# A change to a kernel

A Trainium2 kernel in raw Bass for eight cores. Each change is traced through the code before it is run; then its result is given, and at the end why.

## The inputs

From the reference program:

~~~python
kernel_name = 'mk_sandwich_d1_jaxref_1024_8283ee'
def setup_inputs(seed: int = 0):
    np.random.seed(seed)
    _w = jnp.asarray
    def _L0_attn_setup():
        import jax, jax.numpy as jnp
        import numpy as np
        D_MODEL = 1024
        N_HEADS = 16
        HEAD_DIM = 64
        WINDOW = 512
        ROPE_BASE = 10000.0
        def _rope_tables(L, hd, dtype):
            inv_freq = 1.0 / ROPE_BASE ** (jnp.arange(0, hd, 2, dtype=jnp.float32) / hd)
            freqs = jnp.arange(L, dtype=jnp.float32)[:, None] * inv_freq[None, :]
            cos = jnp.repeat(jnp.cos(freqs), 2, axis=-1).astype(dtype)
            sin = jnp.repeat(jnp.sin(freqs), 2, axis=-1).astype(dtype)
            return (cos, sin)
        def _rotate_half(x):
            x1 = x[..., ::2]
            x2 = x[..., 1::2]
            return jnp.stack((-x2, x1), axis=-1).reshape(x.shape)
        key = jax.random.key(seed)
        k1, k2, k3 = jax.random.split(key, 3)
        x = jax.random.normal(k1, (1, 4096, D_MODEL), jnp.float32)
        w_qkv = jax.random.normal(k2, (D_MODEL, 3 * D_MODEL), jnp.float32) * 0.02
        w_out = jax.random.normal(k3, (D_MODEL, D_MODEL), jnp.float32) * 0.02
        return {'x': x, 'w_qkv': w_qkv, 'w_out': w_out}
    _L0_attn_in = _L0_attn_setup()
    def _L0_ffn_setup():
        import jax, jax.numpy as jnp
        import numpy as np
        DIM = 1024
        def _reference_tuple_inner(x, W_r, W_k, W_v, mu_r, mu_k):
            B, T, C = x.shape
            x_prev = jnp.concatenate([jnp.zeros((B, 1, C), x.dtype), x[:, :-1, :]], axis=1)
            xr = mu_r * x + (1.0 - mu_r) * x_prev
            xk = mu_k * x + (1.0 - mu_k) * x_prev
            r = jax.nn.sigmoid(jnp.einsum('btc,dc->btd', xr, W_r))
            k = jnp.einsum('btc,dc->btd', xk, W_k)
            k_act = jnp.square(jax.nn.relu(k))
            out = r * jnp.einsum('btc,dc->btd', k_act, W_v)
            new_state = x[:, -1, :]
            return (out, new_state)
        key = jax.random.key(seed)
        ks = jax.random.split(key, 6)
        B, T, C = (8, 2048, DIM)
        x = jax.random.normal(ks[0], (B, T, C), dtype=jnp.float32)
        s = 1.0 / np.sqrt(C)
        W_r = jax.random.uniform(ks[1], (C, C), jnp.float32, -s, s)
        W_k = jax.random.uniform(ks[2], (C, C), jnp.float32, -s, s)
        W_v = jax.random.uniform(ks[3], (C, C), jnp.float32, -s, s)
        mu_r = jax.random.uniform(ks[4], (C,), jnp.float32)
        mu_k = jax.random.uniform(ks[5], (C,), jnp.float32)
        return {'x': x, 'W_r': W_r, 'W_k': W_k, 'W_v': W_v, 'mu_r': mu_r, 'mu_k': mu_k}
    _L0_ffn_in = _L0_ffn_setup()
    _d = {
        "L0_attn_x": _L0_attn_in["x"],
        "L0_attn_w_qkv": _L0_attn_in["w_qkv"],
        "L0_attn_w_out": _L0_attn_in["w_out"],
        "L0_ffn_W_r": _L0_ffn_in["W_r"],
        "L0_ffn_W_k": _L0_ffn_in["W_k"],
        "L0_ffn_W_v": _L0_ffn_in["W_v"],
        "L0_ffn_mu_r": _L0_ffn_in["mu_r"],
        "L0_ffn_mu_k": _L0_ffn_in["mu_k"],
    }
    _x0 = _d["L0_attn_x"]
    _d["L0_attn_x"] = jax.random.normal(jax.random.fold_in(jax.random.key(seed), 1), (4, 4096, 1024), dtype=_x0.dtype)
    del _x0
    return _d
~~~

## The kernel

This version passes the check below. Parts that the changes do not touch are left out, as marked.

~~~python
import numpy as np
import ml_dtypes
import concourse.bass as bass
import concourse.mybir as mybir
from concourse.bass_utils import run_bass_kernel_spmd
from contextlib import ExitStack
F32 = mybir.dt.float32
BF16 = mybir.dt.bfloat16
AF = mybir.ActivationFunctionType
ALU = mybir.AluOpType
AX = mybir.AxisListType
bfloat16 = ml_dtypes.bfloat16
D = 1024
NH = 16
HD = 64
EXT = 2560
NT = 20
QT0 = 3
NQ = NT - QT0
OUT_T = 2048
MASKV = -1e30
EPS = 1e-5
R = 6
XR = 5
RV = 6
PR = 4
TS = 16
SEMS = (
# ... lines 29 to 31 left out
    "mv1", "rstd1", "xln", "mm", "free0", "free1", "free2", "free3", "free4", "free5", "free6", "free7", "nat",
    "sc", "mx", "ex", "pt0", "pt1", "pt2", "pt3", "av", "oev",
    "mv2", "rstd2", "nb2", "t1n", "x2",
    "ld0", "ld1", "ld2", "ld3", "ld4", "mix0", "res0", "res1", "res2", "res3", "res4", "res5", "mv3", "rstd3", "xl2", "dif", "mix", "relu", "sig", "mv4", "rstd4", "nb4", "t2", "ob", "obv", "nbv", "store0", "store1", "store2", "store3", "store4", "store5",
)
MM_SLOT = {"x": -2, "k0": 1, "k1": 2, "q0": 3, "kt": 5, "q1": 6, "v0": 8, "qt": 9, "v1": 11, "ot": 40,
           "w0": 44, "w1": 47}
STEP_SLOT = {"xload": -17, "tabload": -21, "stats1": -8, "rstd1": -7, "norm1": -6, "stats2a": 46,
             "stats2b": 48, "rstd2": 48, "nb2": 49, "apply2": 51, "add2": 52, "spill": 54}
HEAD_SLOT = {
# ... lines 42 to 52 left out
KG = 27
QG = 37
V0_SLOT = {"0": 59, "1": 60, "2": 62, "3": 64}
S_OFF = 12
EX_LAG = 2
PT_LAG = 3
AV_LAG = 9
OEV_LAG = 10
# ... lines 61 to 64 left out
UNITS = [("fk", 0), ("fk", 1), ("fk", 2), ("fk", 3), ("fk", 4), ("fk", 5), ("fk", 6), ("fk", 7), ("fr", 0), ("fr", 1),
         ("fr", 2), ("fr", 3), ("fv", 0), ("fv", 1), ("fr", 4), ("fr", 5), ("fv", 2), ("fv", 3), ("fr", 6),
         ("fr", 7), ("fv", 4), ("fv", 5), ("fv", 6), ("fv", 7)]
EARLY_SLOT = {"stats3": 54, "rstd3": 56, "norm3": 58, "tx": 60}
MASK_OFF = 7
ITEM0 = {1: 320, 2: 345, 3: 369}
ITEM_STEP = {1: 3, 2: 2, 3: 3}
ITEM_SLOT = {"ld": -6, "stats3": -1, "rstd3": -1, "norm3": 1, "tx": 3}
MIX_START = {1: 337, 2: 358, 3: 382}
MIX_STEP = {1: 3, 2: 3, 3: 3}
DIF0 = 182
DIF_STEP = 16
POOL_STEP = 3
DIF_LEAD = 3
OUT_LAG = {"ff": 2, "rstd4": 2, "nb4": 3, "t2": 3, "ob": 5, "store": 12, "res": 0}
WF_SLOT = {"wfk": 305, "wfr": 316, "wfv": 327}
WF_STEP = 2
CAST0 = 80
CAST_STEP = 8
FULL_SLOT = 334
SPLIT = 640
HEAD_END = 59
N_FIRST = -30
def slot_table():
    table = {}
# ... lines 90 to 107 left out
        sup, o = divmod(i - 1, 4)
        for what, off in ITEM_SLOT.items():
            table[(what, ITEM0[sup] + ITEM_STEP[sup] * o + off)] = i
    for c in range(8):
        for sup in range(1, 4):
            n = MIX_START[sup] + MIX_STEP[sup] * c // 2
            table[("mix", n)] = 8 * sup + c
            table[("dif", n - DIF_LEAD)] = 8 * sup + c
        table[("dif", DIF0 + DIF_STEP * c)] = c
        for step in range(4):
            table[("pmix", DIF0 + DIF_STEP * c + POOL_STEP * (step + 1))] = 4 * c + step
    for sup in range(4):
# ... lines 120 to 138 left out
AT = slot_table()
N_LAST = max(max(n for what, n in AT), TS * (NT - 1) + S_OFF + 15 + max(AV_LAG, OEV_LAG)) + 1
def tile_at(n, what):
    return AT.get((what, n))
HEAD_USES = {}
MM_ORDER = ("x", "k0", "k1", "q0", "kt", "q1", "vc", "v0", "qt", "v1", "ot", "w0", "w1", "tx", "fk", "fr", "fv")
def mm_units():
    table, uses, open_uses, count = {}, {}, {}, 0
# ... lines 147 to 172 left out
MMI = mm_units()
def rope_units():
    table = {}
    for n in range(N_FIRST, N_LAST):
        for i, kind in enumerate(("k0", "k1", "q0", "q1")):
            t = tile_at(n, kind)
            if t is not None:
                table[(t, i)] = len(table)
    return table
ROPE = rope_units()
def mm_no(kind, t):
    return MMI[(kind, t)][0] + 1
def pair_no(t, p):
    return (t - QT0) * 8 + p
def head_at(n, lag):
    t, h = divmod(n - lag - S_OFF, TS)
    return (t, h) if QT0 <= t < NT else None
def head_no(t, h):
    return (t - QT0) * 16 + h
def group_no(t, g):
    return (t - QT0) * 2 + g
def rope_no(t, i):
    return ROPE[(t, i)]
def build_nc():
    nc = bass.Bass("TRN2", target_bir_lowering=False)
    d_x = nc.dram_tensor("x_ext", [EXT, D], F32, kind="ExternalInput").ap()
    d_wqkv = nc.dram_tensor("wqkv", [D, 3 * D], F32, kind="ExternalInput").ap()
    d_wout = nc.dram_tensor("wout", [D, D], F32, kind="ExternalInput").ap()
    d_wr = nc.dram_tensor("wr", [D, D], F32, kind="ExternalInput").ap()
    d_wk = nc.dram_tensor("wk", [D, D], F32, kind="ExternalInput").ap()
    d_wv = nc.dram_tensor("wv", [D, D], F32, kind="ExternalInput").ap()
    d_tabs = nc.dram_tensor("tabs", [128, EXT], F32, kind="ExternalInput").ap()
    d_mus = nc.dram_tensor("mus", [128, 16], F32, kind="ExternalInput").ap()
    d_consts = nc.dram_tensor("consts", [128, 8], F32, kind="ExternalInput").ap()
    d_ident = nc.dram_tensor("ident", [128, 128], BF16, kind="ExternalInput").ap()
    d_mq = nc.dram_tensor("mq", [128, 5 * 640], BF16, kind="ExternalInput").ap()
    d_out = nc.dram_tensor("out", [OUT_T, D], F32, kind="ExternalOutput").ap()
    d_wff = nc.dram_tensor("wff", [3, D, D], BF16, kind="Internal").ap()
    d_spill = nc.dram_tensor("x2spill", [NQ * 128, D], F32, kind="Internal").ap()
    es = ExitStack()
    S = {n: es.enter_context(nc.semaphore(n)) for n in SEMS}
# ... lines 214 to 220 left out
    with es:
        consts = es.enter_context(nc.sbuf_tensor("sb_consts", [128, 8], F32))
        mus = es.enter_context(nc.sbuf_tensor("sb_mus", [128, 16], F32))
        ident = es.enter_context(nc.sbuf_tensor("sb_ident", [128, 128], BF16))
        wbig = es.enter_context(nc.sbuf_tensor("wbig", [128, 24 * 1024], BF16))
        CE = consts[:, 2:3]
        CH = consts[:, 3:4]
        def wslice(base, c, lo, n):
            return wbig[:, base * 8192 + c * 1024 + lo:base * 8192 + c * 1024 + lo + n]
        with ExitStack() as p1:
            def sb(name, shape, dt):
                return p1.enter_context(nc.sbuf_tensor(name, shape, dt))
# ... lines 233 to 241 left out
            x2T = sb("x2T", [128, 2 * 8 * 520], BF16)
# ... lines 243 to 246 left out
            PT = sb("PT", [128, PR * 1280], BF16)
# ... lines 248 to 254 left out
            st1 = sb("st1", [128, 32], F32)
            st2 = sb("st2", [128, 32], F32)
            st3 = sb("st3", [128, 32], F32)
            st4 = sb("st4", [128, 32], F32)
            PS = p1.enter_context(nc.psum_tensor("PS", [128, 4096], F32))
# ... lines 260 to 272 left out
            xr_half = (xr0[:, 0:4096], PT[:, 0:4096])
            x2_home = (0, 0, 4160, 0)
            mixf = xl2a.ap().bitcast(F32)
            ffb = sneg[:, 0:2048]
            kTf = kT.ap().bitcast(F32)
            rb = qEO.ap().bitcast(F32)
            vf = v_nat.ap().bitcast(F32)
            def mm_col(kind, t):
                return MMI[(kind, t)][1] * 512
            def empty_sem(kind, t):
                return S["free%d" % MMI[(kind, t)][1]]
            def empty_cnt(kind, t):
                return MMI[(kind, t)][2] + 1
            def wait_bank(pe, kind, t):
                bank, uses = MMI[(kind, t)][1:]
                if uses > 0:
                    pe.wait_ge(S["free%d" % bank], uses)
                if bank < 4 and uses == HEAD_USES.get(bank, 0):
                    pe.wait_ge(S["mx"], NQ * 16)
            def wait_head(pe, bank):
                if HEAD_USES.get(bank, 0) > 0:
                    pe.wait_ge(S["free%d" % bank], HEAD_USES[bank])
            def xsem(t):
                return S[("x0", "x1", "x2r", "x3", "x4")[t % XR]]
            def ptsem(pr):
                return S["pt%d" % (pr % PR)]
            def tabsem(t):
                return S["tab%d" % (t % 4)]
            def spsem(t):
                return S["spA"] if t % 2 == 0 else S["spB"]
            def odd_even_cnt(t, first):
                return 16 * ((t - first) // 2 + 1)
            def x_tile(t):
                return xb[:, (t % XR) * 1024:(t % XR) * 1024 + 1024]
            def xlt_part(t, lo, n):
                if t < 2:
                    return t1h[:, t * 1024 + lo:t * 1024 + lo + n]
                if t < 4:
                    return (onat if t == 2 else oTs)[:, lo:lo + n]
                return xlt[:, (t % 2) * 1024 + lo:(t % 2) * 1024 + lo + n]
            def stat(tab, t, k, n):
                return tab[:, (t % 2) * 16 + k:(t % 2) * 16 + k + n]
# ... lines 315 to 328 left out
            def x2_tile(i):
                if i < 5:
                    return x_tile(i + QT0)
                if i < 9:
                    home = (tmpAB, tmpAB, xb, xb)[i - 5]
                    j = (i - 5) % 2
                else:
                    j = (i - 9) % 3 - 1
                    home = xb if j < 0 else tmpAB
                    j = 2 if j < 0 else j
                return home[:, j * 1024:(j + 1) * 1024]
            def xl2_part(i, lo, n):
                if i < 5:
                    return xl2a[:, lo:lo + n]
                return kqnat[:, (i % 2) * 1024 + lo:(i % 2) * 1024 + lo + n]
            def res_tile(g):
                return (kTf if g % 6 < 3 else vf)[:, (g % 3) * 1024:(g % 3) * 1024 + 1024]
            def stat2(tab, i, k, n):
                return tab[:, (i % 2) * 16 + k:(i % 2) * 16 + k + n]
            def spilled(eng, i):
                eng.wait_ge(spsem(i + QT0), odd_even_cnt(i + QT0, QT0))
            def sync_program(sync):
                for dst, src in ((consts, d_consts), (ident, d_ident), (mus, d_mus)):
                    sync.dma_start(out=dst[:], in_=src).then_inc(S["setup"], 16)
                for n in range(N_FIRST, N_LAST):
# ... lines 354 to 421 left out
                    g = tile_at(n, "res")
# ... lines 423 to 433 left out
                    if g is not None:
                        if g == 15:
                            sync.wait_ge(S["obv"], 1)
                            sync.dma_start(out=d_out[g * 128:(g + 1) * 128, 0:SPLIT],
                                           in_=res_tile(g)[:, 0:SPLIT]).then_inc(S["store3"], 16)
                        lo = SPLIT if g == 15 else 0
                        sync.wait_ge(S["ob"], g + 1)
                        sync.dma_start(out=d_out[g * 128:(g + 1) * 128, lo:1024], in_=res_tile(g)[:, lo:1024]).then_inc(
                            S["store%d" % (g % 6)], 16)
                for g in range(10, 16):
                    sync.wait_ge(S["store%d" % (g % 6)], 16 * (g // 6 + 1) + (16 if g == 15 else 0))
            def transposes(pe, kind, t, src, base):
                col = 2 * mm_col(kind, t)
                for c in range(8):
                    last = pe.transpose(PSb[:, col + c * 128:col + (c + 1) * 128],
                                        src[:, base + c * 128:base + (c + 1) * 128], ident[:])
                last.then_inc(S["mm"], 1)
            def product(pe, kind, t, base, lo):
                col = mm_col(kind, t)
                for c in range(8):
                    last = pe.matmul(PSf[:, col:col + 512], xlt_part(t, c * 128, 128),
                                     wslice(base, c, lo, 512), start=(c == 0), stop=(c == 7))
                last.then_inc(S["mm"], 1)
            def inputs(pe, t):
                wait_bank(pe, "x", t)
                pe.wait_ge(S["xln"], t + 1)
                transposes(pe, "x", t, xln, (t % 2) * 1024)
            def partial(pe, kind, t, base, lo, cc):
                col = mm_col(kind, t)
                for c in (2 * cc, 2 * cc + 1):
                    last = pe.matmul(PSf[:, col:col + 512], xlt_part(t, c * 128, 128),
                                     wslice(base, c, lo, 512), start=(c == 0), stop=(c == 7))
                if cc == 3:
                    last.then_inc(S["mm"], 1)
            def head_keys(pe):
                for cc in range(4):
                    pe.wait_ge(S["wk%d" % cc], 16)
                    for t in range(3):
                        if cc == 0:
                            wait_bank(pe, "k0", t)
                            wait_bank(pe, "k1", t)
                            pe.wait_ge(empty_sem("x", t), empty_cnt("x", t))
                        partial(pe, "k0", t, 1, 0, cc)
                        partial(pe, "k1", t, 1, 512, cc)
                    if cc == 1:
                        inputs(pe, 3)
            def head_queries(pe):
                for cc in range(4):
                    pe.wait_ge(S["wq%d" % cc], 16)
                    if cc == 0:
                        wait_bank(pe, "q0", QT0)
                        wait_bank(pe, "q1", QT0)
                    partial(pe, "q0", QT0, 0, 0, cc)
                    partial(pe, "q1", QT0, 0, 512, cc)
            def head_values(pe, cc):
                pe.wait_ge(S["wv%d" % cc], 16)
                if cc == 0:
                    wait_bank(pe, "v0", 0)
                    wait_bank(pe, "v1", 0)
                partial(pe, "v0", 0, 2, 0, cc)
                partial(pe, "v1", 0, 2, 512, cc)
# ... lines 495 to 498 left out
                    pe.wait_ge(empty_sem("qt", t), empty_cnt("qt", t))
# ... lines 500 to 532 left out
            def tensor_program(pe):
                pe.wait_ge(S["setup"], 48)
                for n in range(N_FIRST, N_LAST):
# ... lines 536 to 562 left out
                    t = tile_at(n, "q1")
# ... lines 564 to 573 left out
                    t = tile_at(n, "qt")
# ... lines 575 to 608 left out
                    i = tile_at(n, "tx")
# ... lines 610 to 618 left out
                    if u is not None:
# ... lines 620 to 622 left out
                        if u == 0:
                            pe.wait_ge(S["mix0"], 32)
                        elif j == 0:
                            pe.wait_ge(S["mix"], sup)
                        wait_bank(pe, "fk", u)
                        col = mm_col("fk", u)
                        for c in range(8):
                            last = pe.matmul(PSf[:, col:col + 512], wslice(1, c, j * 128, 128),
                                             xk_home[sup][:, c * 512:c * 512 + 512], start=(c == 0), stop=(c == 7))
                        last.then_inc(S["mm"], 1)
                    u = tile_at(n, "fr")
                    if u is not None:
                        sup, j = divmod(u, 8)
                        o, h = divmod(j, 2)
                        if u == 0:
                            pe.wait_ge(S["wfr"], 64)
                        wait_bank(pe, "fr", u)
                        col = mm_col("fr", u)
                        for c in range(8):
                            last = pe.matmul(PSf[:, col:col + 512],
# ... lines 643 to 691 left out
            def stats3(ve, i):
                if i < 5:
                    ve.wait_ge(S["x2"], i + 1)
                else:
                    ve.wait_ge(S["ld%d" % ((i - 5) % 5)], 16 * ((i - 5) // 5 + 1))
                ve.bn_stats(stat2(st3, i, 0, 6), x2_tile(i)[:, 0:512])
                ve.bn_stats(stat2(st3, i, 6, 6), x2_tile(i)[:, 512:1024])
                ve.drain()
                ve.bn_aggr(stat2(st3, i, 12, 2), stat2(st3, i, 0, 12)).then_inc(S["mv3"], 1)
            def norm3(ve, i):
                ve.wait_ge(S["rstd3"], i + 1)
                if 1 <= i < 5:
                    ve.wait_ge(S["mm"], mm_no("tx", i - 1))
                elif i >= 7:
                    ve.wait_ge(S["mm"], mm_no("tx", i - 2))
                elif i >= 5:
                    ve.wait_ge(S["mm"], mm_no("qt", NT - 1))
                ve.tensor_scalar(xl2_part(i, 0, 1024), x2_tile(i), stat2(st3, i, 12, 1),
                                 stat2(st3, i, 14, 1), ALU.subtract, ALU.mult).then_inc(S["xl2"], 1)
            def mix_chunk(ve, u):
                sup, c = divmod(u, 8)
                cur = x2_home[sup]
                if c == 0:
                    ve.wait_ge(empty_sem("tx", 4 + 4 * sup), empty_cnt("tx", 4 + 4 * sup))
                    if sup == 1:
                        ve.wait_ge(S["av"], NQ * 8)
                        for pr in range(NQ * 8 - PR, NQ * 8):
                            ve.wait_ge(ptsem(pr), 16 * (pr // PR + 1))
                    if sup >= 2:
                        ve.wait_ge(S["mm"], mm_no("fr", (sup - 2) * 8 + 7))
                d = xr_half[sup % 2][:, c * 512:(c + 1) * 512]
                xp = bass.AP(x2T, cur + c * 520 + 7, [[8320, 128], [1, 512]])
                ve.wait_ge(S["dif"], u + 1)
                ve.scalar_tensor_tensor(xk_home[sup][:, c * 512:(c + 1) * 512], d, mus[:, 8 + c:9 + c], xp,
                                        ALU.mult, ALU.add)
                last = ve.scalar_tensor_tensor(d, d, mus[:, c:c + 1], xp, ALU.mult, ALU.add)
                if c == 7:
                    last.then_inc(S["mix"], 1)
            def difference(gp, u):
                sup, c = divmod(u, 8)
                cur = x2_home[sup]
                if c == 0:
                    gp.wait_ge(empty_sem("tx", 4 + 4 * sup), empty_cnt("tx", 4 + 4 * sup))
                    if sup == 1:
                        gp.wait_ge(S["av"], NQ * 8)
                    if sup >= 2:
                        gp.wait_ge(S["mm"], mm_no("fr", (sup - 2) * 8 + 7))
                        gp.tensor_copy(bass.AP(x2T, cur + 7, [[8320, 128], [520, 8], [1, 1]]),
                                       bass.AP(x2T, x2_home[sup - 1] + 519, [[8320, 128], [520, 8], [1, 1]]))
                        gp.drain()
                gp.tensor_tensor(xr_half[sup % 2][:, c * 512:(c + 1) * 512],
                                 bass.AP(x2T, cur + c * 520 + 8, [[8320, 128], [1, 512]]),
                                 bass.AP(x2T, cur + c * 520 + 7, [[8320, 128], [1, 512]]),
                                 ALU.subtract).then_inc(S["dif"], 1)
            def pool_mix(gp, v):
                c, step = divmod(v, 4)
                d = xr_half[0][:, c * 512:(c + 1) * 512]
                xp = bass.AP(x2T, c * 520 + 7, [[8320, 128], [1, 512]])
                if step == 0:
                    gp.wait_ge(S["dif"], c + 1)
                    if c == 0:
                        gp.wait_ge(S["mm"], mm_no("tx", 4))
                if v > 0:
                    gp.wait_ge(S["mix0"], v)
                if step == 0:
                    gp.tensor_scalar(mixf[:], d, mus[:, 8 + c:9 + c], 1.0, ALU.mult, ALU.mult).then_inc(S["mix0"], 1)
                elif step == 1:
                    gp.tensor_tensor(xk_home[0][:, c * 512:(c + 1) * 512], mixf[:], xp,
                                     ALU.add).then_inc(S["mix0"], 1)
                elif step == 2:
                    gp.tensor_scalar(mixf[:], d, mus[:, c:c + 1], 1.0, ALU.mult, ALU.mult).then_inc(S["mix0"], 1)
                else:
                    gp.tensor_tensor(d, mixf[:], xp, ALU.add).then_inc(S["mix0"], 1)
                    if c == 7:
                        gp.wait_ge(S["mix0"], 32)
                        gp.tensor_copy(bass.AP(x2T, 7, [[8320, 128], [520, 8], [1, 1]]),
                                       bass.AP(x2T, 519, [[8320, 128], [520, 8], [1, 1]])).then_inc(S["mix0"], 1)
            def ff_out(ve, u):
                g, h = divmod(u, 2)
                col = mm_col("fv", u)
                ve.wait_ge(S["mm"], mm_no("fv", u))
                ve.wait_ge(S["sig"], u + 1)
                if u == 0:
                    ve.wait_ge(S["ex"], NQ * 16)
                if h == 0 and g >= 2:
                    ve.wait_ge(S["ob"], g - 1)
                fo = (g % 2) * 1024 + h * 512
                ve.tensor_tensor(ffb[:, fo:fo + 512], PSf[:, col:col + 512],
                                 rb[:, (u % 4) * 512:(u % 4) * 512 + 512], ALU.mult).then_inc(empty_sem("fv", u), 1)
                ve.drain()
                ve.bn_stats(stat2(st4, g, 6 * h, 6), ffb[:, fo:fo + 512])
                if h == 1:
                    ve.drain()
                    ve.bn_aggr(stat2(st4, g, 12, 2), stat2(st4, g, 0, 12)).then_inc(S["mv4"], 1)
            def vector_program(ve):
                for n in range(N_FIRST, N_LAST):
# ... lines 788 to 831 left out
                    if t is not None:
                        ve.wait_ge(empty_sem("w1", t), empty_cnt("w1", t))
                        ve.bn_stats(stat(st2, t, 6, 6), t1[:, 512:1024])
                        ve.drain()
                        ve.bn_aggr(stat(st2, t, 12, 2), stat(st2, t, 0, 12)).then_inc(S["mv2"], 1)
                    i = tile_at(n, "norm3")
                    if i is not None:
                        norm3(ve, i)
                    i = tile_at(n, "stats3")
                    if i is not None:
# ... lines 842 to 845 left out
                    g = tile_at(n, "nb4")
                    if g == 15:
# ... lines 848 to 851 left out
                        ve.tensor_scalar(left, left, stat2(st4, g, 12, 1), stat2(st4, g, 14, 1),
                                         ALU.subtract, ALU.mult)
                        ve.wait_ge(S["res3"], 16 * (g // 6 + 1))
                        ve.drain()
                        ve.tensor_tensor(res_tile(g)[:, 0:SPLIT], res_tile(g)[:, 0:SPLIT], left,
                                         ALU.add).then_inc(S["obv"], 1)
                    u = tile_at(n, "mix")
                    if u is not None:
                        mix_chunk(ve, u)
            def rstd_of(sc, tab, t, done):
                sc.activation(stat(tab, t, 14, 1), stat(tab, t, 13, 1), AF.Ln, bias=CE, scale=1.0)
                sc.drain()
                sc.activation(stat(tab, t, 14, 1), stat(tab, t, 14, 1), AF.Exp, bias=0.0, scale=CH).then_inc(S[done], 1)
# ... lines 865 to 880 left out
            def x2T_out(sc, i):
                col = 2 * mm_col("tx", i)
                sc.wait_ge(S["mm"], mm_no("tx", i))
                src = PSb[:, col:col + 1024].rearrange("p (c f) -> p c f", c=8)
                if i == 0:
                    dst = bass.AP(x2T, 7, [[8320, 128], [520, 8], [1, 1]])
                    src = src[:, :, 127:128]
                else:
                    sup, o = divmod(i - 1, 4)
                    if o == 0 and sup == 1:
                        sc.wait_ge(S["mix0"], 33)
                    if o == 0 and sup == 2:
                        sc.wait_ge(S["mm"], mm_no("fk", 7))
                    if o == 0 and sup == 3:
                        sc.wait_ge(S["mix"], 1)
                        sc.wait_ge(S["dif"], 17)
                    dst = bass.AP(x2T, x2_home[sup] + 8 + o * 128, [[8320, 128], [520, 8], [1, 128]])
                sc.activation(dst, src, AF.Copy).then_inc(empty_sem("tx", i), 1)
            def kact_out(sc, u):
                sup, j = divmod(u, 8)
                col = mm_col("fk", u)
                sc.wait_ge(S["mm"], mm_no("fk", u))
                sc.activation(PSf[:, col:col + 512], PSf[:, col:col + 512], AF.Relu).then_inc(S["relu"], 1)
                sc.wait_ge(S["relu"], u + 1)
                if sup > 0 and j == 0:
                    sc.wait_ge(S["mm"], mm_no("fv", sup * 8 - 1))
                sc.activation(kaT[:, j * 512:(j + 1) * 512], PSf[:, col:col + 512],
                              AF.Square).then_inc(empty_sem("fk", u), 1)
            def sig_out(sc, u):
                col = mm_col("fr", u)
                r = rb[:, (u % 4) * 512:(u % 4) * 512 + 512]
                sc.wait_ge(S["mm"], mm_no("fr", u))
                if u == 0:
                    sc.wait_ge(S["mx"], NQ * 16)
                if u >= 4:
                    sc.wait_ge(empty_sem("fv", u - 4), empty_cnt("fv", u - 4))
                sc.activation(r, PSf[:, col:col + 512], AF.Exp, bias=0.0, scale=-1.0).then_inc(empty_sem("fr", u), 1)
                sc.drain()
                sc.activation(r, r, AF.Ln, bias=1.0, scale=1.0)
                sc.drain()
                sc.activation(r, r, AF.Exp, bias=0.0, scale=-1.0).then_inc(S["sig"], 1)
            def scalar_program(sc):
                sc.wait_ge(S["setup"], 48)
                for n in range(N_FIRST, N_LAST):
# ... lines 925 to 950 left out
                    t = tile_at(n, "qt")
# ... lines 952 to 957 left out
                                      AF.Copy).then_inc(empty_sem("qt", t), 1)
# ... lines 959 to 963 left out
                    for h, kind in enumerate(("w0", "w1")):
                        t = tile_at(n, kind)
                        if t is not None:
                            col = mm_col(kind, t)
                            sc.wait_ge(S["mm"], mm_no(kind, t))
                            if t > QT0 and h == 0:
                                sc.wait_ge(S["x2"], t - QT0)
                            sc.activation(t1[:, h * 512:h * 512 + 512], PSf[:, col:col + 512],
                                          AF.Copy).then_inc(empty_sem(kind, t), 1)
                    u = tile_at(n, "fk")
                    if u is not None:
                        kact_out(sc, u)
                    u = tile_at(n, "fr")
                    if u is not None:
                        sig_out(sc, u)
                    i = tile_at(n, "tx")
                    if i is not None:
                        x2T_out(sc, i)
                    t = tile_at(n, "rstd1")
                    if t is not None:
                        sc.wait_ge(S["mv1"], t + 1)
                        rstd_of(sc, st1, t, "rstd1")
                    t = tile_at(n, "rstd2")
                    if t is not None:
                        sc.wait_ge(S["mv2"], t - QT0 + 1)
                        rstd_of(sc, st2, t, "rstd2")
                    t = tile_at(n, "apply2")
                    if t is not None:
                        sc.wait_ge(S["nb2"], t - QT0 + 1)
                        sc.activation(t1[:], t1[:], AF.Identity, bias=stat(st2, t, 15, 1),
                                      scale=stat(st2, t, 14, 1)).then_inc(S["t1n"], 1)
                    i = tile_at(n, "rstd3")
                    if i is not None:
                        sc.wait_ge(S["mv3"], i + 1)
                        rstd_of(sc, st3, i, "rstd3")
                    g = tile_at(n, "rstd4")
                    if g is not None:
                        sc.wait_ge(S["mv4"], g + 1)
                        rstd_of(sc, st4, g, "rstd4")
                    g = tile_at(n, "t2")
                    if g is not None:
                        fo = (g % 2) * 1024 + (SPLIT if g == 15 else 0)
                        end = (g % 2) * 1024 + 1024
                        if g == 15:
                            sc.wait_ge(S["nbv"], 1)
                        else:
                            sc.wait_ge(S["nb4"], g + 1)
                        sc.activation(ffb[:, fo:end], ffb[:, fo:end], AF.Identity,
                                      bias=stat2(st4, g, 15, 1), scale=stat2(st4, g, 14, 1)).then_inc(S["t2"], 1)
            def weight_load(gp, dst, src, sem, chunks=True):
                for c in range(4):
                    gp.dma_start(out=dst[:, 2 * c:2 * c + 2, :], in_=src[:, 2 * c:2 * c + 2, :]).then_inc(
                        S[sem + str(c) if chunks else sem], 16)
            def gpsimd_program(gp):
# ... lines 1018 to 1026 left out
                for n in range(N_FIRST, N_LAST):
                    for i, kind in ((0, "k0"), (1, "k1"), (2, "q0"), (3, "q1")):
                        t = tile_at(n, kind)
                        if t is not None:
# ... lines 1031 to 1034 left out
                            if i == 0 and t > 1:
                                gp.wait_ge(S["mm"], mm_no("kt", 0 if t == 2 else t - 1))
                            if i == 2:
                                gp.wait_ge(S["mm"], mm_no("qt", t - 1) if t > QT0 else mm_no("kt", 1))
                            gp.tensor_tensor(dst[:, (i % 2) * 512:(i % 2) * 512 + 512], tmpA[:, toff:toff + 512],
                                             tmpB[:, toff:toff + 512], ALU.add).then_inc(S["nat"], 1)
                    t = tile_at(n, "nb2")
                    if t is not None:
                        gp.wait_ge(S["rstd2"], t - QT0 + 1)
                        gp.tensor_scalar(stat(st2, t, 15, 1), stat(st2, t, 12, 1), stat(st2, t, 14, 1), -1.0,
                                         ALU.mult, ALU.mult).then_inc(S["nb2"], 1)
                    u = tile_at(n, "dif")
                    if u is not None:
                        difference(gp, u)
                    v = tile_at(n, "pmix")
                    if v is not None:
                        pool_mix(gp, v)
                    t = tile_at(n, "add2")
                    if t is not None:
                        gp.wait_ge(S["t1n"], t - QT0 + 1)
                        gp.tensor_tensor(x_tile(t), x_tile(t), t1[:], ALU.add).then_inc(S["x2"], 1)
                    i = tile_at(n, "cast")
# ... lines 1057 to 1059 left out
                                     in_=(d_wk, d_wr, d_wv)[m][r * 128:(r + 1) * 128, :]).then_inc(
                            S[("castk", "castr", "castv")[m]], 16)
                    g = tile_at(n, "nb4")
                    if g is not None and g < 15:
                        gp.wait_ge(S["rstd4"], g + 1)
                        gp.tensor_scalar(stat2(st4, g, 15, 1), stat2(st4, g, 12, 1), stat2(st4, g, 14, 1), -1.0,
                                         ALU.mult, ALU.mult).then_inc(S["nb4"], 1)
                    g = tile_at(n, "ob")
                    if g is not None:
                        lo = SPLIT if g == 15 else 0
                        fo = (g % 2) * 1024
                        gp.wait_ge(S["t2"], g + 1)
                        gp.wait_ge(S["res%d" % (g % 6)], 16 * (g // 6 + 1))
                        gp.tensor_tensor(res_tile(g)[:, lo:1024], res_tile(g)[:, lo:1024], ffb[:, fo + lo:fo + 1024],
                                         ALU.add).then_inc(S["ob"], 1)
            with nc.Block() as block:
                block.sync(sync_program)
                block.tensor(tensor_program)
# ... lines 1078 to 1101 left out
    mus = np.zeros((128, 16), np.float32)
# ... lines 1103 to 1106 left out
def _consts_for(half):
    consts = np.zeros((128, 8), np.float32)
    consts[:, 2] = EPS
    consts[:, 3] = -0.5
    return consts
def _tabs_for(pos):
    p = np.maximum(pos, 0).astype(np.float64)
    inv_freq = 1.0 / 10000.0 ** (np.arange(0, HD, 2, dtype=np.float64) / HD)
    fr = p[:, None] * inv_freq[None, :]
    cos = np.cos(fr)
    sin = np.sin(fr)
    t = np.zeros((EXT, 128), np.float32)
    t[:, 0:32] = cos
    t[:, 32:64] = cos
    t[:, 64:96] = -sin
    t[:, 96:128] = sin
    return t
def _tabs_sbufmajor(t):
    out = np.zeros((128, EXT), np.float32)
    for j in range(NT):
        out[:, j * 128:(j + 1) * 128] = t[j * 128:(j + 1) * 128, :]
    return out
def _mq_for(half):
    ii = np.arange(128)
    first = np.where(ii[None, :] >= ii[:, None] + 1, 0.0, MASKV).astype(np.float32)
    diag = np.where(ii[None, :] <= ii[:, None], 0.0, MASKV).astype(np.float32)
    out = np.zeros((128, 5, 640), np.float32)
    out[:, :, 0:128] = first[:, None, :]
    out[:, :, 512:640] = diag[:, None, :]
    if half == 0:
        for q in range(4):
            out[:, q, 0:(4 - q) * 128] = MASKV
    return out.reshape(128, 5 * 640).astype(bfloat16)
# ... lines 1140 to 1168 left out
    res = run_bass_kernel_spmd(nc, in_maps, core_ids=list(range(8)))
# ... lines 1170 to 1175 left out
~~~

## The check

Each version is built for the chip and then run in the instruction-level simulator with its race detector on. The run must end, and the outputs must be finite and agree with the reference within bounds. A version can fail by a data race, a semaphore race, a deadlock, NaN or inf, wrong values, a read of memory that it has not written, or a refusal by the build. The simulator fills memory that was never written with NaN and refuses most reads of bytes that still belong to an earlier tile.

## Change 1, to the kernel above

~~~diff
--- before.py
+++ after.py
@@ -32,7 +32,7 @@
     "mv1", "rstd1", "xln", "mm", "free0", "free1", "free2", "free3", "free4", "free5", "free6", "free7", "nat",
     "sc", "mx", "ex", "pt0", "pt1", "pt2", "pt3", "av", "oev",
     "mv2", "rstd2", "nb2", "t1n", "x2",
-    "ld0", "ld1", "ld2", "ld3", "ld4", "mix0", "res0", "res1", "res2", "res3", "res4", "res5", "mv3", "rstd3", "xl2", "dif", "mix", "relu", "sig", "mv4", "rstd4", "nb4", "t2", "ob", "obv", "nbv", "store0", "store1", "store2", "store3", "store4", "store5",
+    "ld0", "ld1", "ld2", "ld3", "ld4", "mix0", "res0", "res1", "res2", "res3", "res4", "res5", "mv3", "rstd3", "nb3", "mixr", "mud", "obl", "xl2", "dif", "mix", "relu", "mv4", "rstd4", "nb4", "t2", "ob", "obv", "nbv", "store0", "store1", "store2", "store3", "store4", "store5",
 )
 MM_SLOT = {"x": -2, "k0": 1, "k1": 2, "q0": 3, "kt": 5, "q1": 6, "v0": 8, "qt": 9, "v1": 11, "ot": 40,
            "w0": 44, "w1": 47}
@@ -76,6 +76,8 @@
 DIF_STEP = 16
 POOL_STEP = 3
 DIF_LEAD = 3
+RMIX_LAG = 3
+SMIX_LAG = 1
 OUT_LAG = {"ff": 2, "rstd4": 2, "nb4": 3, "t2": 3, "ob": 5, "store": 12, "res": 0}
 WF_SLOT = {"wfk": 305, "wfr": 316, "wfv": 327}
 WF_STEP = 2
@@ -113,6 +115,8 @@
             n = MIX_START[sup] + MIX_STEP[sup] * c // 2
             table[("mix", n)] = 8 * sup + c
             table[("dif", n - DIF_LEAD)] = 8 * sup + c
+            table[("rmix", n + RMIX_LAG)] = 8 * sup + c
+            table[("smix", n + SMIX_LAG)] = 8 * sup + c
         table[("dif", DIF0 + DIF_STEP * c)] = c
         for step in range(4):
             table[("pmix", DIF0 + DIF_STEP * c + POOL_STEP * (step + 1))] = 4 * c + step
@@ -273,6 +277,7 @@
             xr_half = (xr0[:, 0:4096], PT[:, 0:4096])
             x2_home = (0, 0, 4160, 0)
             mixf = xl2a.ap().bitcast(F32)
+            mixfs = (mixf, tabs)
             ffb = sneg[:, 0:2048]
             kTf = kT.ap().bitcast(F32)
             rb = qEO.ap().bitcast(F32)
@@ -437,7 +442,10 @@
                             sync.dma_start(out=d_out[g * 128:(g + 1) * 128, 0:SPLIT],
                                            in_=res_tile(g)[:, 0:SPLIT]).then_inc(S["store3"], 16)
                         lo = SPLIT if g == 15 else 0
-                        sync.wait_ge(S["ob"], g + 1)
+                        if g < 15:
+                            sync.wait_ge(S["ob"], g + 1)
+                        else:
+                            sync.wait_ge(S["obl"], 1)
                         sync.dma_start(out=d_out[g * 128:(g + 1) * 128, lo:1024], in_=res_tile(g)[:, lo:1024]).then_inc(
                             S["store%d" % (g % 6)], 16)
                 for g in range(10, 16):
@@ -623,7 +631,7 @@
                         if u == 0:
                             pe.wait_ge(S["mix0"], 32)
                         elif j == 0:
-                            pe.wait_ge(S["mix"], sup)
+                            pe.wait_ge(S["mix"], 8 * sup)
                         wait_bank(pe, "fk", u)
                         col = mm_col("fk", u)
                         for c in range(8):
@@ -636,6 +644,8 @@
                         o, h = divmod(j, 2)
                         if u == 0:
                             pe.wait_ge(S["wfr"], 64)
+                        elif j == 0:
+                            pe.wait_ge(S["mixr"], 8 * sup)
                         wait_bank(pe, "fr", u)
                         col = mm_col("fr", u)
                         for c in range(8):
@@ -694,18 +704,16 @@
                     ve.wait_ge(S["x2"], i + 1)
                 else:
                     ve.wait_ge(S["ld%d" % ((i - 5) % 5)], 16 * ((i - 5) // 5 + 1))
+                if i >= 7:
+                    ve.wait_ge(S["nb3"], i - 6)
                 ve.bn_stats(stat2(st3, i, 0, 6), x2_tile(i)[:, 0:512])
                 ve.bn_stats(stat2(st3, i, 6, 6), x2_tile(i)[:, 512:1024])
                 ve.drain()
                 ve.bn_aggr(stat2(st3, i, 12, 2), stat2(st3, i, 0, 12)).then_inc(S["mv3"], 1)
             def norm3(ve, i):
                 ve.wait_ge(S["rstd3"], i + 1)
-                if 1 <= i < 5:
+                if i >= 1:
                     ve.wait_ge(S["mm"], mm_no("tx", i - 1))
-                elif i >= 7:
-                    ve.wait_ge(S["mm"], mm_no("tx", i - 2))
-                elif i >= 5:
-                    ve.wait_ge(S["mm"], mm_no("qt", NT - 1))
                 ve.tensor_scalar(xl2_part(i, 0, 1024), x2_tile(i), stat2(st3, i, 12, 1),
                                  stat2(st3, i, 14, 1), ALU.subtract, ALU.mult).then_inc(S["xl2"], 1)
             def mix_chunk(ve, u):
@@ -723,10 +731,24 @@
                 xp = bass.AP(x2T, cur + c * 520 + 7, [[8320, 128], [1, 512]])
                 ve.wait_ge(S["dif"], u + 1)
                 ve.scalar_tensor_tensor(xk_home[sup][:, c * 512:(c + 1) * 512], d, mus[:, 8 + c:9 + c], xp,
-                                        ALU.mult, ALU.add)
-                last = ve.scalar_tensor_tensor(d, d, mus[:, c:c + 1], xp, ALU.mult, ALU.add)
-                if c == 7:
-                    last.then_inc(S["mix"], 1)
+                                        ALU.mult, ALU.add).then_inc(S["mix"], 1)
+            def mix_receptance(gp, u):
+                sup, c = divmod(u, 8)
+                d = xr_half[sup % 2][:, c * 512:(c + 1) * 512]
+                xp = bass.AP(x2T, x2_home[sup] + c * 520 + 7, [[8320, 128], [1, 512]])
+                gp.wait_ge(S["mud"], u - 7)
+                gp.wait_ge(S["mix"], u - 7)
+                gp.tensor_tensor(d, mixfs[u % 2][:, 0:512], xp, ALU.add).then_inc(S["mixr"], 1)
+            def scaled_difference(sc, u):
+                sup, c = divmod(u, 8)
+                if u == 8:
+                    sc.wait_ge(S["mix0"], 32)
+                    sc.wait_ge(empty_sem("q1", NT - 1), empty_cnt("q1", NT - 1))
+                sc.wait_ge(S["dif"], u + 1)
+                if u >= 10:
+                    sc.wait_ge(S["mixr"], u - 9)
+                sc.activation(mixfs[u % 2][:, 0:512], xr_half[sup % 2][:, c * 512:(c + 1) * 512], AF.Copy,
+                              scale=mus[:, c:c + 1]).then_inc(S["mud"], 1)
             def difference(gp, u):
                 sup, c = divmod(u, 8)
                 cur = x2_home[sup]
@@ -766,11 +788,18 @@
                         gp.wait_ge(S["mix0"], 32)
                         gp.tensor_copy(bass.AP(x2T, 7, [[8320, 128], [520, 8], [1, 1]]),
                                        bass.AP(x2T, 519, [[8320, 128], [520, 8], [1, 1]])).then_inc(S["mix0"], 1)
+            def outputs(eng, g):
+                lo = SPLIT if g == 15 else 0
+                fo = (g % 2) * 1024
+                eng.wait_ge(S["t2"], g + 1)
+                eng.wait_ge(S["res%d" % (g % 6)], 16 * (g // 6 + 1))
+                eng.tensor_tensor(res_tile(g)[:, lo:1024], res_tile(g)[:, lo:1024], ffb[:, fo + lo:fo + 1024],
+                                  ALU.add).then_inc(S["ob" if g < 15 else "obl"], 1)
             def ff_out(ve, u):
                 g, h = divmod(u, 2)
                 col = mm_col("fv", u)
                 ve.wait_ge(S["mm"], mm_no("fv", u))
-                ve.wait_ge(S["sig"], u + 1)
+                ve.wait_ge(empty_sem("fr", u), empty_cnt("fr", u))
                 if u == 0:
                     ve.wait_ge(S["ex"], NQ * 16)
                 if h == 0 and g >= 2:
@@ -835,7 +864,7 @@
                         ve.drain()
                         ve.bn_aggr(stat(st2, t, 12, 2), stat(st2, t, 0, 12)).then_inc(S["mv2"], 1)
                     i = tile_at(n, "norm3")
-                    if i is not None:
+                    if i is not None and i < 5:
                         norm3(ve, i)
                     i = tile_at(n, "stats3")
                     if i is not None:
@@ -855,6 +884,9 @@
                         ve.drain()
                         ve.tensor_tensor(res_tile(g)[:, 0:SPLIT], res_tile(g)[:, 0:SPLIT], left,
                                          ALU.add).then_inc(S["obv"], 1)
+                    g = tile_at(n, "ob")
+                    if g is not None and g < 15:
+                        outputs(ve, g)
                     u = tile_at(n, "mix")
                     if u is not None:
                         mix_chunk(ve, u)
@@ -892,7 +924,7 @@
                     if o == 0 and sup == 2:
                         sc.wait_ge(S["mm"], mm_no("fk", 7))
                     if o == 0 and sup == 3:
-                        sc.wait_ge(S["mix"], 1)
+                        sc.wait_ge(S["mixr"], 8)
                         sc.wait_ge(S["dif"], 17)
                     dst = bass.AP(x2T, x2_home[sup] + 8 + o * 128, [[8320, 128], [520, 8], [1, 128]])
                 sc.activation(dst, src, AF.Copy).then_inc(empty_sem("tx", i), 1)
@@ -914,11 +946,7 @@
                     sc.wait_ge(S["mx"], NQ * 16)
                 if u >= 4:
                     sc.wait_ge(empty_sem("fv", u - 4), empty_cnt("fv", u - 4))
-                sc.activation(r, PSf[:, col:col + 512], AF.Exp, bias=0.0, scale=-1.0).then_inc(empty_sem("fr", u), 1)
-                sc.drain()
-                sc.activation(r, r, AF.Ln, bias=1.0, scale=1.0)
-                sc.drain()
-                sc.activation(r, r, AF.Exp, bias=0.0, scale=-1.0).then_inc(S["sig"], 1)
+                sc.activation(r, PSf[:, col:col + 512], AF.Sigmoid).then_inc(empty_sem("fr", u), 1)
             def scalar_program(sc):
                 sc.wait_ge(S["setup"], 48)
                 for n in range(N_FIRST, N_LAST):
@@ -970,6 +998,9 @@
                                 sc.wait_ge(S["x2"], t - QT0)
                             sc.activation(t1[:, h * 512:h * 512 + 512], PSf[:, col:col + 512],
                                           AF.Copy).then_inc(empty_sem(kind, t), 1)
+                    u = tile_at(n, "smix")
+                    if u is not None:
+                        scaled_difference(sc, u)
                     u = tile_at(n, "fk")
                     if u is not None:
                         kact_out(sc, u)
@@ -979,27 +1010,21 @@
                     i = tile_at(n, "tx")
                     if i is not None:
                         x2T_out(sc, i)
+                    i = tile_at(n, "norm3")
+                    if i is not None and i >= 5:
+                        sc.wait_ge(S["nb3"], i - 4)
+                        sc.wait_ge(S["mm"], mm_no("tx", i - 2) if i >= 7 else mm_no("qt", NT - 1))
+                        sc.activation(xl2_part(i, 0, 1024), x2_tile(i), AF.Identity, bias=stat2(st3, i, 15, 1),
+                                      scale=stat2(st3, i, 14, 1)).then_inc(S["xl2"], 1)
                     t = tile_at(n, "rstd1")
-                    if t is not None:
+                    if t is not None and t < 5:
                         sc.wait_ge(S["mv1"], t + 1)
                         rstd_of(sc, st1, t, "rstd1")
-                    t = tile_at(n, "rstd2")
-                    if t is not None:
-                        sc.wait_ge(S["mv2"], t - QT0 + 1)
-                        rstd_of(sc, st2, t, "rstd2")
                     t = tile_at(n, "apply2")
                     if t is not None:
                         sc.wait_ge(S["nb2"], t - QT0 + 1)
                         sc.activation(t1[:], t1[:], AF.Identity, bias=stat(st2, t, 15, 1),
                                       scale=stat(st2, t, 14, 1)).then_inc(S["t1n"], 1)
-                    i = tile_at(n, "rstd3")
-                    if i is not None:
-                        sc.wait_ge(S["mv3"], i + 1)
-                        rstd_of(sc, st3, i, "rstd3")
-                    g = tile_at(n, "rstd4")
-                    if g is not None:
-                        sc.wait_ge(S["mv4"], g + 1)
-                        rstd_of(sc, st4, g, "rstd4")
                     g = tile_at(n, "t2")
                     if g is not None:
                         fo = (g % 2) * 1024 + (SPLIT if g == 15 else 0)
@@ -1010,6 +1035,14 @@
                             sc.wait_ge(S["nb4"], g + 1)
                         sc.activation(ffb[:, fo:end], ffb[:, fo:end], AF.Identity,
                                       bias=stat2(st4, g, 15, 1), scale=stat2(st4, g, 14, 1)).then_inc(S["t2"], 1)
+            def rstd_pool(gp, tab, done):
+                gp.tensor_scalar(tab[:, 14:15], tab[:, 13:14], EPS, 1.0, ALU.add, ALU.mult)
+                gp.drain()
+                gp.tensor_tensor(tab[:, 14:15], tab[:, 14:15], CH, ALU.pow).then_inc(S[done], 1)
+            def scaled_mean(gp, tab, done):
+                gp.drain()
+                gp.tensor_scalar(tab[:, 15:16], tab[:, 12:13], tab[:, 14:15], -1.0, ALU.mult, ALU.mult).then_inc(
+                    S[done], 1)
             def weight_load(gp, dst, src, sem, chunks=True):
                 for c in range(4):
                     gp.dma_start(out=dst[:, 2 * c:2 * c + 2, :], in_=src[:, 2 * c:2 * c + 2, :]).then_inc(
@@ -1038,14 +1071,31 @@
                                 gp.wait_ge(S["mm"], mm_no("qt", t - 1) if t > QT0 else mm_no("kt", 1))
                             gp.tensor_tensor(dst[:, (i % 2) * 512:(i % 2) * 512 + 512], tmpA[:, toff:toff + 512],
                                              tmpB[:, toff:toff + 512], ALU.add).then_inc(S["nat"], 1)
+                    t = tile_at(n, "rstd1")
+                    if t is not None and t >= 5:
+                        gp.wait_ge(S["mv1"], t + 1)
+                        rstd_pool(gp, stat(st1, t, 0, 16), "rstd1")
                     t = tile_at(n, "nb2")
                     if t is not None:
-                        gp.wait_ge(S["rstd2"], t - QT0 + 1)
-                        gp.tensor_scalar(stat(st2, t, 15, 1), stat(st2, t, 12, 1), stat(st2, t, 14, 1), -1.0,
-                                         ALU.mult, ALU.mult).then_inc(S["nb2"], 1)
+                        gp.wait_ge(S["mv2"], t - QT0 + 1)
+                        if t >= QT0 + 2:
+                            gp.wait_ge(S["t1n"], t - QT0 - 1)
+                        rstd_pool(gp, stat(st2, t, 0, 16), "rstd2")
+                        scaled_mean(gp, stat(st2, t, 0, 16), "nb2")
+                    i = tile_at(n, "rstd3")
+                    if i is not None:
+                        gp.wait_ge(S["mv3"], i + 1)
+                        if i >= 2:
+                            gp.wait_ge(S["xl2"], i - 1)
+                        rstd_pool(gp, stat2(st3, i, 0, 16), "rstd3")
+                        if i >= 5:
+                            scaled_mean(gp, stat2(st3, i, 0, 16), "nb3")
                     u = tile_at(n, "dif")
                     if u is not None:
                         difference(gp, u)
+                    u = tile_at(n, "rmix")
+                    if u is not None:
+                        mix_receptance(gp, u)
                     v = tile_at(n, "pmix")
                     if v is not None:
                         pool_mix(gp, v)
@@ -1060,18 +1110,16 @@
                                      in_=(d_wk, d_wr, d_wv)[m][r * 128:(r + 1) * 128, :]).then_inc(
                             S[("castk", "castr", "castv")[m]], 16)
                     g = tile_at(n, "nb4")
-                    if g is not None and g < 15:
-                        gp.wait_ge(S["rstd4"], g + 1)
-                        gp.tensor_scalar(stat2(st4, g, 15, 1), stat2(st4, g, 12, 1), stat2(st4, g, 14, 1), -1.0,
-                                         ALU.mult, ALU.mult).then_inc(S["nb4"], 1)
+                    if g is not None:
+                        gp.wait_ge(S["mv4"], g + 1)
+                        if g >= 2:
+                            gp.wait_ge(S["t2"], g - 1)
+                        rstd_pool(gp, stat2(st4, g, 0, 16), "rstd4")
+                        if g < 15:
+                            scaled_mean(gp, stat2(st4, g, 0, 16), "nb4")
                     g = tile_at(n, "ob")
-                    if g is not None:
-                        lo = SPLIT if g == 15 else 0
-                        fo = (g % 2) * 1024
-                        gp.wait_ge(S["t2"], g + 1)
-                        gp.wait_ge(S["res%d" % (g % 6)], 16 * (g // 6 + 1))
-                        gp.tensor_tensor(res_tile(g)[:, lo:1024], res_tile(g)[:, lo:1024], ffb[:, fo + lo:fo + 1024],
-                                         ALU.add).then_inc(S["ob"], 1)
+                    if g == 15:
+                        outputs(gp, g)
             with nc.Block() as block:
                 block.sync(sync_program)
                 block.tensor(tensor_program)
~~~

### Trace

1. The hunks, in the diff's order.
 - `SEMS`: drops `sig`, adds `nb3`, `mixr`, `mud`, `obl`.
 - Slots: `rmix` at n+3, `smix` at n+1, for u = 8..31.
 - `mixfs = (mixf, tabs)`: two fp32 scratch areas of 512.
 - sync: the last store of g=15 waits on `obl`.
 - PE: `fk` waits `mix` 8*sup; `fr` with j=0 waits `mixr` 8*sup.
 - `stats3` gains an `nb3` wait; vector `norm3` keeps only i<5.
 - `mix_chunk` loses its second product; `scaled_difference` (ScalarE) and `mix_receptance` (GpSimd) replace it.
 - `outputs`: on VectorE for g<15, on GpSimd for g=15.
 - `ff_out` waits on the `fr` bank's free semaphore; `sig_out` is one `AF.Sigmoid`.
 - `x2T_out` for sup 3 waits `mixr` 8.
 - ScalarE takes norm3 for i>=5; GpSimd takes rstd1 for t>=5 and every rstd2, rstd3, rstd4.

2. Is the new three-engine mix ordered? At u=8, GpSimd's `difference` writes d and raises `dif` to 9. VectorE waits `dif` 9, reads d and raises `mix` to 1. ScalarE waits `dif` 9, writes d*mu to `mixfs[0]` and raises `mud` to 1. GpSimd waits `mud` and `mix` >= u-7 = 1, then overwrites d. Both readers of old d are done. At u=31 the two waits are 24, the total of 24 increments. At u=10 ScalarE waits `mixr` >= 1, so u=8 has read `mixfs[0]`; u=31 waits 22, so u=29 has read `mixfs[1]`. Every reuse is covered.

3. Who owned the scratch before? `mixf` is the bytes of `xl2a`; its last users are tx 4 and `pool_mix`. At u=8 ScalarE waits `mix0` 32, which the 32nd pool step posts after its read. `tabs` was read by rope; the wait is `empty_cnt("q1", NT - 1)`, the last rope kind of the last tile. The rope body and the declaration of `tabs` are left out, so its width and the exact releasing instruction rest unseen. Four table semaphores and 128 fp32 columns per tile agree with 512. Nothing printed contradicts it.

4. Can the new slots form a cycle? Sup 1 mixes sit at 337, 338, 340, 341, 343, 344, 346, 347. The `dif` slots are three earlier, `smix` 338..348, `rmix` 340..350. `smix` u waits `rmix` u-2, whose slot is n(u-2)+3, while n(u) = n(u-2)+3 and `smix` is at n(u)+1. Each wait points to an earlier slot. Sup 2 `rmix` ends at 371, before sup 3's first `rmix` at 385, so no `rmix` key is overwritten there. `rmix` itself waits for no matmul. PE's `fr` 8 waits for slot 350's work; the lines giving PE slots are left out, but that work depends on stats and mixes, not on `fr` 8.

5. Is d or x2T overwritten early? `fr` with j=0 waits `mixr` 8, 16, 24: all of xr for that sup. Sup 2's first `difference` waits matmul `fr` 7 before reusing half 0; sup 3's waits `fr` 15. Home 0 serves sups 1 and 3. x2T_out for i=13 waits `mixr` 8, and each `mixr` follows its `mix`, so VectorE and GpSimd have both read sup 1; `dif` 17 covers the halo copy and its last column. ScalarE reads d only, not x2T.

6. st3 uses two slots by parity. GpSimd's rstd3(i) waits `xl2` >= i-1, so norm(i-2) has read columns 14 and 15: at i=7 the wait is 6, norm 5 done. `stats3(7)` waits `nb3` >= 1, so GpSimd has read columns 12 and 13 of i=5; i=16 waits 10, item 14. For i=5 and 6 the earlier readers are GpSimd's rstd3(3) and rstd3(4), for which VectorE's norm 3 and 4 waited on `rstd3`, and those norms themselves, which the `ve.drain()` before `bn_aggr` covers. The slots run stats and rstd at -1, norm at +1, tx at +3. Item 12: 350, 350, 352, 354; `difference` 16 at 355 follows. Among these slots of item 12 and `difference` 16 no wait points forward.

7. Can `xl2` or `rstd1`, now raised by two engines, be met by the wrong increment? norm3(5) on ScalarE waits `nb3` 1, which needs `mv3` 6 from `stats3(5)`, issued on VectorE after norm3(4) and behind a `ve.drain()`. So increment 5 precedes increment 6. For `rstd1`, GpSimd's t=5 needs `mv1` 6, and VectorE's norm1(4) at slot -6 of tile 4, which consumes rstd1(4), precedes stats1(5) at -8 of tile 5, if those head tiles keep the printed step slots; the head lines are left out. Ordered on what is printed.

8. xl2 buffers: ScalarE norm i>=7 waits matmul tx i-2, and 5 and 6 wait `qt` of the last tile, the last reader of `kqnat`. The old conditions moved whole. VectorE's i=1..4 keep tx i-1. The reload lines for `x2_tile` in sync are left out.

9. st2: nb2 waits `mv2`, then `t1n` >= t-QT0-1, which is apply2 of t-2; at t=5 that is 1. `bn_aggr` of t follows the w1 copy, which follows ScalarE's `x2` wait and so add2 and nb2 of t-1. st4: g=2 waits `t2` 1, so columns 14 and 15 of g=0 are read. For g=15 GpSimd raises `rstd4` to 16 and VectorE makes `nbv`; its wait line is left out.

10. Does VectorE now wait on itself in `ff_out`, `ob` >= g-1? g=2: fv4 is unit 20, ff at lag 2 gives 22; ob 0 follows fv1, unit 13, at 18. g=3: 24 against fv3's 17+5 = 22. Later sups lie farther apart, and stretched slots only widen the gap. At the end, nb4(15) and ob(14) may share a slot, nb4 first; it needs `mv4` 16 and `t2` 14, neither waiting on ob(14). g=15 raises `obl` once, sync waits `obl` 1, and the left part still uses `obv`. Columns 640..1023 and 0..639 stay apart.

11. `ff_out` without `sig`: the sigmoid that writes r also increments the fr bank's free semaphore, so the wait covers r. Reuse of r is held by the kept `u >= 4` wait on fv u-4, and u=0 keeps the `mx` wait.

12. Legality. GpSimd touches only SBUF in `rstd_pool`, `scaled_mean`, `mix_receptance`. Same-engine reads of column 14 are separated by `gp.drain()`, and core k owns the same 16 partitions for both. (var+eps)^-0.5 uses `CH` = -0.5; the exponent's DMA precedes GpSimd through ScalarE's `setup` wait, then rstd1, VectorE and `mv1`. Whether `ALU.pow` in `tensor_tensor` is accepted on GpSimd the Trainium skill does not say. The scale pointer on `AF.Copy` is a per-partition operand, which the Trainium skill's ScalarE page allows beside the function. `Sigmoid` is listed there as an activation.

13. Forecast: no race, cycle or wrong count was found. The riskiest new access is GpSimd's in-place overwrite of d with two readers on other engines, closed by `gp.wait_ge(S["mud"], u - 7)` and `gp.wait_ge(S["mix"], u - 7)`. The remaining doubts are the unseen `tabs` release and the GpSimd power. A pass is expected.

Verdict before the run: it passes the check (chance of passing: 77 in 100).

### Result

The version passed the check.

## Why change 1 passed

A near version failed with a semaphore race:

~~~text
SemaphoreRace: SP (I-726) waits for semaphore $188 ob >= 15, which can be met by DVE (I-8393) (incremented it to 15) and also by Pool (I-10732) (incremented it to 16): on hardware the wait may pass after either.
~~~

From that version to this one:

~~~diff
--- before.py
+++ after.py
@@ -33,5 +33,5 @@
     "sc", "mx", "ex", "pt0", "pt1", "pt2", "pt3", "av", "oev",
     "mv2", "rstd2", "nb2", "t1n", "x2",
-    "ld0", "ld1", "ld2", "ld3", "ld4", "mix0", "res0", "res1", "res2", "res3", "res4", "res5", "mv3", "rstd3", "nb3", "mixr", "mud", "xl2", "dif", "mix", "relu", "mv4", "rstd4", "nb4", "t2", "ob", "obv", "nbv", "store0", "store1", "store2", "store3", "store4", "store5",
+    "ld0", "ld1", "ld2", "ld3", "ld4", "mix0", "res0", "res1", "res2", "res3", "res4", "res5", "mv3", "rstd3", "nb3", "mixr", "mud", "obl", "xl2", "dif", "mix", "relu", "mv4", "rstd4", "nb4", "t2", "ob", "obv", "nbv", "store0", "store1", "store2", "store3", "store4", "store5",
 )
 MM_SLOT = {"x": -2, "k0": 1, "k1": 2, "q0": 3, "kt": 5, "q1": 6, "v0": 8, "qt": 9, "v1": 11, "ot": 40,
@@ -443,5 +443,8 @@
                                            in_=res_tile(g)[:, 0:SPLIT]).then_inc(S["store3"], 16)
                         lo = SPLIT if g == 15 else 0
-                        sync.wait_ge(S["ob"], g + 1)
+                        if g < 15:
+                            sync.wait_ge(S["ob"], g + 1)
+                        else:
+                            sync.wait_ge(S["obl"], 1)
                         sync.dma_start(out=d_out[g * 128:(g + 1) * 128, lo:1024], in_=res_tile(g)[:, lo:1024]).then_inc(
                             S["store%d" % (g % 6)], 16)
@@ -792,5 +795,5 @@
                 eng.wait_ge(S["res%d" % (g % 6)], 16 * (g // 6 + 1))
                 eng.tensor_tensor(res_tile(g)[:, lo:1024], res_tile(g)[:, lo:1024], ffb[:, fo + lo:fo + 1024],
-                                  ALU.add).then_inc(S["ob"], 1)
+                                  ALU.add).then_inc(S["ob" if g < 15 else "obl"], 1)
             def ff_out(ve, u):
                 g, h = divmod(u, 2)
~~~

The break in the near version was the split of `outputs`: VectorE now does g=0..14 and GpSimd g=15, two engines on one output semaphore. Nothing printed orders GpSimd's g=15 add after VectorE's g=14 add: one waits `t2` 16 and `res3`, the other `t2` 15 and `res2`, both posted by other engines.

The near version raised `ob` from both. Its message shows SP waiting `ob >= 15`, that is g=14, with DVE raising it to 15 and Pool to 16. If Pool's came first, 15 would be reached while the g=14 add was still running, and SP could store an unfinished tile. The rule behind the message is that, with increments of 1 as here, an increment which a wait does not count must be ordered after the wait or after the increments that the wait counts.

The differing lines close it: `S["ob" if g < 15 else "obl"]` sends Pool's single increment elsewhere, and sync uses `sync.wait_ge(S["obl"], 1)` for g=15. `ob` then has 15 increments, all VectorE's in order.

The other risk, GpSimd overwriting d while VectorE and ScalarE read it, is closed by `gp.wait_ge(S["mud"], u - 7)` and `gp.wait_ge(S["mix"], u - 7)`: at u=8 both ask for 1, at u=31 for 24.

On a chip. No chip run of this version is shown, and a pass in the simulator leaves that open.

The trace in hindsight. The forecast was right. Step 10 held the deciding fact, "g=15 raises `obl` once, sync waits `obl` 1", but as a count; it did not say that sharing `ob` would race. Step 2 closed the in-place mix.

Step 12 is not false but only partly shown in "the exponent's DMA precedes GpSimd through ScalarE's `setup` wait, then rstd1, VectorE and `mv1`": for t=5 the link is rstd1 of an earlier tile on ScalarE, through norm1 lines left out.

Step 10 overstates in "Later sups lie farther apart": if each sup runs the printed `UNITS`, g=6 and g=7 have the same unit gaps as g=2 and g=3, and only the groups that open a sup lie farther apart. The order it concludes still holds.

Steps 3, 4, 7, 8 and 9 rested partly on left-out lines. The pass settles, for the simulator, the `tabs` release and the acceptance of `ALU.pow` on GpSimd.

To carry over. When part of a loop's work moves to a second engine, check each semaphore both would raise: unless each increment that a wait does not count is ordered after that wait or after the increments it counts, give the moved part its own semaphore and point its waiter there.
